# A change to a kernel

A Trainium2 kernel in raw Bass. Each change is traced through the code before it is run; then its result is given, and at the end why.

## The inputs

From the reference program:

~~~python
kernel_name = 'mk_xattn_ffn_d2_seqx_r4_353de1'
~~~

The reference program's inputs, by name, type and shape:

~~~text
x: float32 [8, 256, 512]
ctx_2048: float32 [8, 256, 512]
L0_xattn_theta_w: float32 [128, 256]
L0_xattn_theta_b: float32 [128]
L0_xattn_phi_w: float32 [128, 256]
L0_xattn_phi_b: float32 [128]
L0_xattn_g_w: float32 [128, 256]
L0_xattn_g_b: float32 [128]
L0_xattn_ln_gamma: float32 [128, 512]
L0_xattn_ln_beta: float32 [128, 512]
L0_xattn_out_w: float32 [256, 128]
L0_xattn_out_b: float32 [256]
L0_ffn_w_gating: float32 [2, 512, 2048]
L0_ffn_w_linear: float32 [2048, 512]
L1_xattn_gamma: float32 []
L1_ffn_gate_w: float32 [8, 512]
L1_ffn_gate_b: float32 [8]
L1_ffn_bias: float32 [8]
L1_ffn_w1: float32 [8, 352, 512]
L1_ffn_b1: float32 [8, 352]
L1_ffn_w2: float32 [8, 512, 352]
L1_ffn_b2: float32 [8, 512]
~~~

## The kernel

This version passes the check below. Parts that the changes do not touch are left out, as marked.

~~~python
import math
from contextlib import ExitStack
from dataclasses import dataclass
import concourse.bass as bass
from concourse import mybir
F32 = mybir.dt.float32
BF16 = mybir.dt.bfloat16
F8 = mybir.dt.float8e4
U32 = mybir.dt.uint32
ALU = mybir.AluOpType
ACT = mybir.ActivationFunctionType
AX = mybir.AxisListType
P = 128
# ... lines 14 to 22 left out
def wait_apart(eng, *counts):
    for sem, value in counts:
        wait(eng, sem, value)
    eng.nop(nofuse=True)
class Room:
    def __init__(self, *areas):
        self.areas, self.at = areas, [0] * len(areas)
    def take(self, shape, dt=F32):
        count = math.prod(shape[1:])
        words = -(-count * (2 if dt == BF16 else 4) // 32) * 8
        k = next(k for k, area in enumerate(self.areas) if self.at[k] + words <= area.shape[1])
# ... lines 34 to 51 left out
class Banks:
    def __init__(self, nc, st, D):
        def ps(name, shape):
            return st.enter_context(nc.psum_tensor("ps_" + name, shape, F32))
        self.R = [ps(f"r{k}", [P, D]) for k in range(2)]
# ... lines 57 to 59 left out
def latent_attention(nc, block, banks, G, late, early, X, ident_b, ones_f, mean_f, neg_half, x_in, ctx_in, w, load_ffn, fill, constants, const_ok, B, S, D, L, st):
    DC = S // P
    TC = D // P
    if True:
        def sb(name, shape, dt=F32):
            return early.take(shape, dt)
        def kept(name, shape, dt=F32):
            return late.take(shape, dt)
        def sem(name):
            return st.enter_context(nc.semaphore("l0_" + name))
# ... lines 70 to 100 left out
        R, ST, PV, SM = banks.R, banks.ST, banks.PV, banks.SM
# ... lines 102 to 279 left out
        def _(act):
            act.preload_act_table_set("natural_log_exp_and_others")
            for k, name in enumerate(("theta_b", "phi_b", "g_b")):
# ... lines 283 to 334 left out
        def deviations(dve, n):
# ... lines 336 to 338 left out
            dve.tensor_tensor(dev[:, 0:1], tmv[:, 0:1], mu[:, :], ALU.subtract).then_inc(dev_ok, 1)
            dve.wait_ge(dev_ok, 3 * n - 1)
            dve.scalar_tensor_tensor(out=dev[:, 1:2], in0=dev[:, 0:1], scalar=dev[:, 0:1], in1=tmv[:, 1:2],
                                     op0=ALU.mult, op1=ALU.add).then_inc(dev_ok, 1)
# ... lines 343 to 345 left out
        def scaled(dve, n):
            dve.wait_ge(norm_in, 32)
            dve.wait_ge(dev_ok, 3 * n - 2)
            dve.scalar_tensor_tensor(out=txb[:, :], in0=txb[:, :], scalar=mu[:, 0:1], in1=gamma[:, :],
                                     op0=ALU.subtract, op1=ALU.mult).then_inc(t1_ok, 1)
        def shifted(dve, n):
            dve.wait_ge(trs_ok, n)
            dve.wait_ge(t1_ok, n)
            dve.scalar_tensor_tensor(out=txb[:, :], in0=txb[:, :], scalar=trs[:, 0:1], in1=beta[:, :],
                                     op0=ALU.mult, op1=ALU.add).then_inc(bet_ok, 1)
        def normalized(dve, i):
            dve.wait_ge(r0_ok, i)
            dve.tensor_tensor(sr[:, :], SM[:, :], r0[:, :], ALU.mult).then_inc(sr_ok, 1)
            dve.wait_ge(sr_ok, i)
            dve.scalar_tensor_tensor(out=rs[:, :], in0=sr[:, :], scalar=2.0, in1=r0[:, :],
                                     op0=ALU.subtract, op1=ALU.mult).then_inc(recip_ok, 1)
# ... lines 362 to 364 left out
            dve.scalar_tensor_tensor(out=tx[:, :], in0=PV[:, :], scalar=-1.0, in1=rs[:, :],
                                     op0=ALU.mult, op1=ALU.mult).then_inc(tx_ok, 1)
# ... lines 367 to 379 left out
        def _(dve):
# ... lines 381 to 393 left out
            def normal_rows(i):
# ... lines 395 to 397 left out
                for c in range(DC):
                    dve.tensor_scalar(xln[:, c, :], X[:, bass.ds(i * DC + c, 1), :], mv[:, c, 0:1], rstd[:, c:c + 1],
                                      ALU.subtract, ALU.mult).then_inc(ln_ok, 1)
            def low_x(i, par):
# ... lines 402 to 404 left out
                dve.tensor_tensor(xl[par][:, :, :], xln[:, :, :], xh[par][:, :, :], ALU.subtract).then_inc(xl_ok, 1)
# ... lines 406 to 409 left out
            def low_part(i, n, high, low):
                dve.wait_ge(high_ok, 2 * i + 1 + n)
                dve.scalar_tensor_tensor(out=low[:, :], in0=R[n][:, :], scalar=bias[:, n:n + 1], in1=high[:, :],
                                         op0=ALU.add, op1=ALU.subtract).then_inc(low_ok, 1)
            def step(i, par, half, now, back, back2, more):
# ... lines 415 to 417 left out
                for j in range(TC):
                    dve.wait_ge(a_ps, TC * i + j + 1)
                    dve.tensor_reduce(negm[:, j:j + 1], A[j % 2][:, :], AX.X, ALU.max, negate=True).then_inc(max_ok, 1)
# ... lines 421 to 424 left out
                dve.tensor_tensor(mhl[:, :, 1], negm[:, :], mhl[:, :, 0], ALU.subtract).then_inc(mlo_ok, 1)
# ... lines 426 to 480 left out
        def _(pool):
# ... lines 482 to 491 left out
            pool.tensor_tensor(wtl[:, :, :, :], wt[:, 1:3, :, :], wth[:, :, :, :], ALU.subtract).then_inc(wtl_ok, 1)
# ... lines 493 to 513 left out
            for k, part in enumerate((psa, psb)):
# ... lines 515 to 522 left out
class ExpertWeights:
    def __init__(self, sb, D, H, E):
        self.FC, self.HC, self.H, self.E, self.D = D // P, -(-H // P), H, E, D
        self.full = (self.HC - 1) * D
# ... lines 527 to 529 left out
class GroupOperands:
    G = 4
    def __init__(self, nc, st, banks, ident_b, neg_half, D, HC):
        G, FC = self.G, D // P
        def sb(name, shape, dt=F32):
            return st.enter_context(nc.sbuf_tensor("f0_" + name, shape, dt))
        def sem(name):
            return st.enter_context(nc.semaphore("f0_" + name))
# ... lines 538 to 558 left out
    def normal_rows(self, dve, X, g, rows):
        dve.wait_ge(self.rstd_ok, g + 1)
        wait(dve, self.xb_ok, g)
        for r in rows:
            dve.tensor_scalar(self.x8[:, r, :], X[:, bass.ds(g * self.G + r, 1), :], self.mv[:, r, 0:1], self.rstd[:, r:r + 1],
                              ALU.subtract, ALU.mult, saturate=False).then_inc(self.x8_ok, 1)
# ... lines 565 to 586 left out
def gated_ffn(nc, block, banks, ops, last, st, X, wg8, wl8, w8_ok, fill, fill_spare, F, ctx_in, ident_f, neg_half, EW, w1, w2, w2b, D, HID, NT):
# ... lines 588 to 592 left out
    if True:
        def sb(name, shape, dt=F32):
            return st.enter_context(nc.sbuf_tensor("f0_" + name, shape, dt))
        def sem(name):
            return st.enter_context(nc.semaphore("f0_" + name))
        gate = [sb(f"gate{k}", [P, TOK], BF16) for k in range(2)]
        up = [sb(f"up{k}", [P, TOK], BF16) for k in range(2)]
# ... lines 600 to 608 left out
        s1_in, s2_in, hi_ok, lo1_ok, lo2_ok = (sem(n) for n in ("s1", "s2", "hi", "lo1", "lo2"))
        @block.sync
        def _(sp):
            for e in range(EW.E):
# ... lines 613 to 617 left out
                sp.dma_start(stage2[:, 0:EW.full], w2[e]).then_inc(s2_in, 16)
                for rows in (slice(0, EW.rest - 1), slice(EW.rest - 1, EW.rest)):
                    sp.dma_start(stage2[rows, EW.full:EW.full + D], w2b[e, rows]).then_inc(s2_in, 16)
# ... lines 621 to 715 left out
        def _(dve):
            def split(e, part):
                full, rest = slice(0, EW.full), slice(EW.full, EW.full + D)
# ... lines 719 to 721 left out
                if part == 1:
                    dve.wait_ge(hi_ok, 3 * e + 1)
                    dve.tensor_tensor(EW.w1[1][:, e, :], stage1[:, :], EW.w1[0][:, e, :], ALU.subtract).then_inc(lo1_ok, 1)
                for n, (rows, cols) in enumerate(((P, full), (EW.rest, rest))):
# ... lines 726 to 728 left out
                    if part == 3 + 2 * n:
                        dve.wait_ge(hi_ok, 3 * e + 2 + n)
                        dve.tensor_tensor(EW.w2[1][0:rows, e, cols], stage2[0:rows, cols], EW.w2[0][0:rows, e, cols], ALU.subtract)\
                            .then_inc(lo2_ok, 1)
            LATE = (1, 2, 3, 4, 5, 6, 9, 10, 12, 13, 14, 15)
            def group(g, more):
                wait(dve, y_ps, g * G)
                for m in range(HC):
# ... lines 737 to 740 left out
                    dve.tensor_tensor(prod[m % 2][:, :], gate[m % 2][:, :], up[m % 2][:, :], ALU.mult).then_inc(prod_ok, 1)
# ... lines 742 to 772 left out
                else:
                    for k in range(2 * F.TC):
                        dve.wait_ge(F.a_ps, k + 1)
                        dve.tensor_reduce(F.negm[:, 2 * (k % 2):2 * (k % 2) + 2, k // 2], TPF[:, :, :], AX.X, ALU.max, negate=True)\
# ... lines 777 to 804 left out
class FirstUnit:
    def __init__(self, nc, st, D, DH):
        HU, TC = P // DH, D // P
        def sb(name, shape, dt=F32):
            return st.enter_context(nc.sbuf_tensor("h_" + name, shape, dt))
        def sem(name):
            return st.enter_context(nc.semaphore("h_" + name))
# ... lines 812 to 825 left out
    def load_stack(self, sp, u, stack, parts, stack_ok):
        for h in range(self.HU):
            of_head = slice(self.DH * h, self.DH * h + self.DH)
            for r, (keys, queries) in enumerate(((0, 2), (1, 2), (0, 3))):
# ... lines 830 to 840 left out
    def queries(self, dve, X, u):
        dve.wait_ge(self.rstd_ok, u + 1)
        wait(dve, self.ql_ok, u)
        dve.tensor_scalar(self.qf[:, :], X[:, u, :], self.mv[:, 0:1], self.rstd[:, :], ALU.subtract, ALU.mult).then_inc(self.qf_ok, 1)
# ... lines 845 to 854 left out
    def low_keys(self, pool, parts, u):
        pool.wait_ge(self.kh_ok, u + 1)
        pool.tensor_tensor(parts[:, 1, :], self.kf[:, :], parts[:, 0, :], ALU.subtract).then_inc(self.kl_ok, 1)
    def low_queries(self, pool, parts, u):
        pool.wait_ge(self.qh_ok, u + 1)
        pool.tensor_tensor(parts[:, 3, :], self.qf[:, :], parts[:, 2, :], ALU.subtract).then_inc(self.ql_ok, 1)
# ... lines 861 to 864 left out
        self.R = R
# ... lines 866 to 881 left out
class ExpertTiles:
    YS = 8
    def __init__(self, nc, st, R, T, EW, ident_b, TILES, rooms):
        def sem(name):
            return st.enter_context(nc.semaphore("ex_" + name))
        self.R, self.T, self.TILES, self.ident_b = R, T, TILES, ident_b
        self.D, self.E, self.H, self.FC, self.HC = EW.D, EW.E, EW.H, EW.FC, EW.HC
# ... lines 889 to 921 left out
    def turn(self, pe, i):
        wait(pe, self.ht_ok, i - 1)
        for n, (part, made) in enumerate(((self.hh, self.hh_ok), (self.hl, self.hl_ok))):
# ... lines 925 to 954 left out
        for parts, one in ((self.hh, 1.0), (self.hl, 0.0)):
# ... lines 956 to 966 left out
    def low_parts(self, dve, i):
        dve.wait_ge(self.hh_ok, i + 1)
        wait(dve, self.ht_ps, i - 1)
        dve.tensor_tensor(self.hl[i % 2][:, 0:self.H], self.hf[i % 2][:, :], self.hh[i % 2][:, 0:self.H], ALU.subtract).then_inc(self.hl_ok, 1)
    def weighted(self, dve, i):
# ... lines 972 to 977 left out
        dve.tensor_scalar(self.y[i % self.YS][:, :], self.YP[i % 2][:, :], T.tags[i % T.TAGS][:, bass.ds(e + 1, 1)], None, ALU.mult)\
# ... lines 979 to 999 left out
def head_attention(nc, spent, F, T, X, R, ident_f, ones_f, neg_half, ctx_in, ctxt_in, gamma_in, b1, gate_w, gate_b, gate_bias, slots_x, cleared, out, out_rows, copied, EW, ident_b, D, DH, E, TILES):
# ... lines 1001 to 1003 left out
    NU = X.shape[1]
    STEPS = HU * TC
    CYCLES = STEPS // 2
    SCALE = float(DH) ** -0.5
# ... lines 1008 to 1014 left out
    BATCHES = [range(0, 4), range(4, 8), range(8, 11), range(11, 14), range(14, 15), range(15, 16)]
    SOONER = BATCHES[1][-1] + 1
    SOON = 8
    assert SOONER * 2 * P - E * (P - 1) > (SOON - 1) * P
    turn = {}
    for u in range(NU):
        for s in range(STEPS):
            if s == ROWS_AT:
                turn["mix", u] = len(turn)
            turn["scores", u, s] = len(turn)
        if u >= 2:
            turn["turned", u - 2] = len(turn)
    turn["mix", NU] = len(turn)
    turn["turned", NU - 2] = len(turn)
    turn["ranks", 3] = len(turn)
    turn["mix", NU + 1] = len(turn)
    turn["turned", NU - 1] = len(turn)
    turn["mix", NU + 2] = len(turn)
    turn["ranks", 4] = len(turn)
    turn["ranks", 5] = len(turn)
    for u in range(1, NU):
        turn["rows", u] = turn["mix", u - 1]
    for j in range(NU):
        turn["logits", j] = turn["mix", j + 3]
    for n in range(3):
        turn["ranks", n] = turn["mix", BATCHES[n][-1] + 4]
    def done(*key):
        return turn[key] + 1
    st = ExitStack()
    with st:
        def sb(name, shape, dt=F32):
            return st.enter_context(nc.sbuf_tensor("l1_" + name, shape, dt))
        def ps(name, shape, dt=F32):
            return st.enter_context(nc.psum_tensor("l1_" + name, shape, dt))
        def sem(name):
            return st.enter_context(nc.semaphore("l1_" + name))
        stack = [F.stack, sb("stack1", [P, 2, HU, D], BF16)]
        VT = [sb(f"vt{k}", [P, TC, P]) for k in range(2)]
        kf, qf = F.kf, F.qf
        parts = [F.parts, sb("parts1", [P, 4, D], BF16)]
        kh, kl, qh, ql = ([p[:, n] for p in parts] for n in range(4))
        negm = [F.negm, sb("negm1", [P, HU, TC])]
        mrow = [F.mrow, sb("mrow1", [HU * TC, P], BF16)]
        PT = [[T.room[:, (HU * r + h) * D:(HU * r + h + 1) * D] for h in range(HU)] for r in range(RING)]
        pvs = [sb(f"pvs{k}", [P, D]) for k in range(2)]
        sums, r0, sr = (sb(n, [P, D]) for n in ("sums", "r0", "sr"))
        gam, neg_gam = sb("gam", [P, 1]), sb("neg_gam", [P, 1])
        gw, gb = sb("gw", [P, FC, E]), sb("gb", [P, 2, E])
        rst6, rmv, rveps, rrstd = sb("rst6", [P, 6]), sb("rmv", [P, 2]), sb("rveps", [P, 1]), sb("rrstd", [P, 1])
        xn, xt = sb("xn", [P, D]), sb("xt", [P, FC, P])
        rows_kept = [sb(f"kept{k}", [P, R.width]) for k in range(KEPT)]
        kept = [r.bitcast(BF16) for r in rows_kept]
        score = sb("score", [P, NU, E])
        top = sb("top", [P, NU, 8])
        which, which_f = sb("which", [P, 4, 8], U32), sb("which_f", [P, NU, 2])
        pick = sb("pick", [P, 4, 2, E])
        both = sb("both", [P, 4, E], BF16)
        ranks, counts = sb("ranks", [P, 4, E]), sb("counts", [P, 4, E])
# ... lines 1073 to 1079 stand in the diff
        rest, shift, early_base = sb("rest", [P, E]), sb("shift", [P, E]), sb("early_base", [P, E])
        expert_f, skip_f, row_f = sb("expert_f", [P, TILES]), sb("skip_f", [P, TILES]), sb("row_f", [P, TILES])
        parity = sb("parity", [P, TILES + 1])
        turn_at = sb("turn_at", [P, TILES])
        weight, den = sb("weight", [P, 4, E]), sb("den", [P, 4])
# ... lines 1085 to 1090 stand in the diff
        soon_skipped = lower[:, 0:SOON, :]
        last_stack = stack[1][:, :, :, :].rearrange("p a h d -> p (a h d)")
        last_parts = parts[1][:, :, :].rearrange("p n d -> p (n d)")
        wide = last_stack.bitcast(F32)
        first_parts = parts[0][:, :, :].rearrange("p n d -> p (n d)").bitcast(F32)
        at = 8 * H
        def four(ap):
            return ap.rearrange("p (n m t) -> p n m t", n=2, t=P)
        tiles = ExpertTiles(nc, st, R, T, EW, ident_b, TILES, {
            "pre": [wide[:, k * H:(k + 1) * H] for k in range(2)],
            "hf": [wide[:, (2 + k) * H:(3 + k) * H] for k in range(2)],
            "hh": [last_stack[:, at + k * HW:at + (k + 1) * HW] for k in range(2)],
            "hl": [last_stack[:, at + 2 * HW:at + 3 * HW], last_parts[:, 0:HW]],
            "ht": [four(last_parts[:, (1 + 2 * k) * HW:(3 + 2 * k) * HW]) for k in range(2)],
            "y": [first_parts[:, 0:D], first_parts[:, D:2 * D], kf, qf, pvs[0], pvs[1], sums, r0],
            "HP": [A[0][:, k, :] for k in range(2)],
            "HT": [four(A[1][:, k, 0:HW].bitcast(BF16)) for k in range(2)],
            "YP": [PV, SM]})
        gam_ok, set_ok, kf_ok = sem("gam"), F.set_ok, F.kf_ok
        stack_ok = [F.stack_ok, sem("stack1")]
        vt_ok = [sem("vt0"), sem("vt1")]
        row_in = [F.row_in, sem("row1")]
        kh_ok, kl_ok, qh_ok, ql_ok, qf_ok = F.kh_ok, F.kl_ok, F.qh_ok, F.ql_ok, F.qf_ok
        a_ps, max_ok = F.a_ps, F.max_ok
        b_ps, b_ok = sem("bps"), sem("bok")
        pv_ps, sum_ps, pv_ok, sums_ok = (sem(n) for n in ("pvps", "sumps", "pv", "sums"))
        ln_ok, r0_ok, sr_ok, vr_ok, ng_ok = (sem(n) for n in ("ln", "r0", "sr", "vr", "ng"))
        tx_ok, res_ok = sem("tx"), sem("res")
        w_in, const_ok, start_ok = sem("w"), sem("const"), sem("start")
        rstat_ok, raggr_ok, rveps_ok, rrstd_ok, xn_ok = (sem(n) for n in ("rstat", "raggr", "rveps", "rrstd", "xn"))
        hi_ok, lo_ok, both_ok, slots_ok, step_ok = (sem(n) for n in ("hi", "lo", "both", "slots", "step"))
        over_ok, weight_ok, tag_ok, gates_ok, table_ok = sem("over"), sem("weight"), sem("tag"), sem("gates"), sem("table")
        ready_ok = sem("ready")
        sent = [sem(f"sent{k}") for k in range(KEPT)]
        block = st.enter_context(nc.Block())
        def weights_at(u, c, h):
            return PT[(TC * u + c) % RING][h]
        @block.sync
        def _(sp):
            sp.sem_clear(spent)
            sp.dma_start(gam[:, :], gamma_in.to_broadcast([P, 1])).then_inc(gam_ok, 16)
            def load_stack(u):
                sp.wait_ge(kl_ok, u + 1)
                sp.wait_ge(ql_ok, u + 1)
                if u >= 2:
                    sp.wait_ge(b_ok, done("scores", u - 2, STEPS - 1))
                F.load_stack(sp, u, stack[u % 2], parts[u % 2], stack_ok[u % 2])
            def load_values(u):
                wait(sp, pv_ps, TC * (u - 1))
                sp.dma_start(VT[u % 2][:, :, :], ctxt_in[:, u * TC:u * TC + TC, :]).then_inc(vt_ok[u % 2], 16)
            def place_rows(u):
                sp.wait_ge(b_ok, done("rows", u))
                F.place_rows(sp, stack[u % 2], mrow[u % 2], row_in[u % 2])
            def store_rows(j):
                sp.wait_ge(res_ok, j + 1)
                sp.dma_start(out_rows[:, j, :], X[:, j, :]).then_inc(copied[j // SOONER], 16)
            load_values(0)
# ... lines 1148 to 1153 left out
            sp.dma_start(gb[:, 0, :], gate_b.to_broadcast([P, E])).then_inc(w_in, 16)
            sp.dma_start(gb[:, 1, :], gate_bias.to_broadcast([P, E])).then_inc(w_in, 16)
# ... lines 1156 to 1166 left out
            for k in range(KEPT):
                sp.wait_ge(sent[k], 32 * ((SOONER - 1 - k) // KEPT + 1))
# ... lines 1169 to 1171 left out
            b1_wide = b1.to_broadcast([P, E * H]).rearrange("p (e h) -> p e h", e=E)
# ... lines 1173 to 1187 left out
        def _(pe):
# ... lines 1189 to 1209 left out
            def rank(n, t):
                N = len(BATCHES[n]) * E
                pe.wait_ge(both_ok, n + 1)
                chosen = both[:, 0:len(BATCHES[n]), :]
                pe.matmul(B[t % 2][:, RANKS:RANKS + N], before[:, :], chosen, start=True, stop=True)
                return pe.matmul(B[t % 2][:, COUNTS:COUNTS + N], ones_b[:, :], chosen, start=True, stop=True)
            def mix(u):
# ... lines 1217 to 1220 left out
                for n in range(3):
                    if turn["ranks", n] == t:
# ... lines 1223 to 1226 left out
            def last_rank(n):
                t = turn["ranks", n]
# ... lines 1229 to 1318 left out
        def _(act):
# ... lines 1320 to 1322 left out
            def ranks_out(n, t):
                N = len(BATCHES[n])
                wait(act, slots_ok, n)
                act.activation(ranks[:, 0:N, :], B[t % 2][:, RANKS:RANKS + N * E], ACT.Copy)
                return act.activation(counts[:, 0:N, :], B[t % 2][:, COUNTS:COUNTS + N * E], ACT.Copy)
            def mix_out(u):
                t = turn["mix", u]
                act.wait_ge(b_ps, t + 1)
                if 0 <= u - 3 < NU:
                    ins = act.activation(score[:, u - 3, :], B[t % 2][:, LOGITS:LOGITS + E], ACT.Copy)
                for n in range(3):
                    if turn["ranks", n] == t:
# ... lines 1335 to 1338 left out
            def last_ranks_out(n):
                t = turn["ranks", n]
                act.wait_ge(b_ps, t + 1)
                ranks_out(n, t).then_inc(b_ok, 1)
            def gate_weights(n):
                N = len(BATCHES[n])
                act.wait_ge(over_ok, n + 1)
                act.activation(weight[:, 0:N, :], weight[:, 0:N, :], ACT.Exp).then_inc(weight_ok, 1)
# ... lines 1347 to 1438 left out
        def _(dve):
            def maxima(u, j):
                if j == 0 and u >= 3:
                    dve.wait_ge(b_ok, done("rows", u - 2))
                for half in range(2):
                    dve.wait_ge(a_ps, 2 * (TC * u + j) + half + 1)
                    dve.tensor_reduce(negm[u % 2][:, 2 * half:2 * half + 2, j], A[half][:, :, :], AX.X, ALU.max, negate=True)\
                        .then_inc(max_ok, 1)
            def normalise(u):
                dve.wait_ge(sr_ok, u + 1)
                dve.wait_ge(vr_ok, u + 1)
                dve.scalar_tensor_tensor(out=pvs[u % 2][:, :], in0=sr[:, :], scalar=2.0, in1=pvs[u % 2][:, :],
                                         op0=ALU.subtract, op1=ALU.mult).then_inc(tx_ok, 1)
            def row_statistics(j):
                dve.wait_ge(res_ok, j + 1)
                wait(dve, rrstd_ok, j)
                dve.bn_stats(rst6[:, :], X[:, j, :]).then_inc(rstat_ok, 1)
                wait_apart(dve, (rstat_ok, j + 1), (xn_ok, j))
                dve.bn_aggr(rmv[:, :], rst6[:, :]).then_inc(raggr_ok, 1)
                dve.wait_ge(raggr_ok, j + 1)
                dve.tensor_scalar(rveps[:, :], rmv[:, 1:2], EPS, None, ALU.add).then_inc(rveps_ok, 1)
            def normal_rows(j):
                dve.wait_ge(rrstd_ok, j + 1)
                if j:
                    dve.wait_ge(b_ps, done("turned", j - 1))
                    dve.wait_ge(lo_ok, j)
                dve.tensor_scalar(xn[:, :], X[:, j, :], rmv[:, 0:1], rrstd[:, :], ALU.subtract, ALU.mult).then_inc(xn_ok, 1)
            steps = [0]
            def done_step(ins):
                steps[0] += 1
                ins.then_inc(step_ok, 1)
                dve.wait_ge(step_ok, steps[0])
            def across(ap, shape):
                return ap.to_broadcast(shape)
            def choose(n):
                js = BATCHES[n]
                N, lo, hi = len(js), js[0], js[-1] + 1
                dve.wait_ge(b_ok, done("logits", hi - 1))
                for side in range(2):
                    done_step(dve.tensor_tensor(score[:, lo:hi, :], score[:, lo:hi, :], across(gb[:, side:side + 1, :], [P, N, E]), ALU.add))
                for j in js:
                    ins = dve.max(top[:, j, :], score[:, j, :])
                done_step(ins)
                for k, j in enumerate(js):
                    ins = dve.max_index(which[:, k, :], top[:, j, :], score[:, j, :])
                done_step(ins)
                done_step(dve.tensor_copy(which_f[:, lo:hi, :], which[:, 0:N, 0:2]))
                for k in range(2):
                    ins = dve.tensor_tensor(pick[:, 0:N, k, :], across(numbers[:, None, 0:E], [P, N, E]),
                                            across(which_f[:, lo:hi, k:k + 1], [P, N, E]), ALU.is_equal)
                done_step(ins)
                dve.tensor_tensor(both[:, 0:N, :], pick[:, 0:N, 0, :], pick[:, 0:N, 1, :], ALU.add).then_inc(both_ok, 1)
                dve.tensor_tensor(weight[:, 0:N, :], score[:, lo:hi, :], across(top[:, lo:hi, 0:1], [P, N, E]), ALU.subtract).then_inc(over_ok, 1)
            def gates(n):
                js = BATCHES[n]
                N = len(js)
                dve.wait_ge(weight_ok, n + 1)
                dve.wait_ge(both_ok, n + 1)
                done_step(dve.tensor_tensor(weight[:, 0:N, :], weight[:, 0:N, :], both[:, 0:N, :], ALU.mult))
                done_step(dve.tensor_reduce(den[:, 0:N], weight[:, 0:N, :], AX.X, ALU.add))
                done_step(dve.reciprocal(den[:, 0:N], den[:, 0:N]))
                for k, j in enumerate(js):
                    if j >= KEPT:
                        dve.wait_ge(sent[j % KEPT], 32 * (j // KEPT))
                    ins = dve.tensor_scalar(rows_kept[j % KEPT][:, R.tag_at + 1:R.tag_at + R.tag], weight[:, k, :], den[:, k:k + 1], None, ALU.mult)
                ins.then_inc(gates_ok, 1)
            def place_batch(n):
# ... lines 1506 to 1514 stand in the diff
                done_step(dve.tensor_reduce(slot_f[:, lo:hi, :], mine[:, 0:N, :, :], AX.X, ALU.add))
                dve.tensor_copy(R.slot[:, lo:hi, :], slot_f[:, lo:hi, :]).then_inc(slots_ok, 1)
            def counted_tiles(to, counts, limit):
                done_step(dve.scalar_tensor_tensor(out=over[:, :, 0:limit], in0=across(numbers[:, None, 0:limit], [P, E, limit]), scalar=float(P),
                                                   in1=across(counts[:, :, None], [P, E, limit]), op0=ALU.mult, op1=ALU.is_lt))
                done_step(dve.tensor_reduce(to[:, :], over[:, :, 0:limit], AX.X, ALU.add))
            def ends_of(each):
                done_step(dve.tensor_tensor(lower[:, :, :], tri[:, :, :], across(each[:, None, :], [P, E, E]), ALU.mult))
                done_step(dve.tensor_reduce(base[:, :], lower[:, :, :], AX.X, ALU.add))
                done_step(dve.tensor_tensor(end[:, :], base[:, :], each[:, :], ALU.add))
            def fill_table(lo, hi, gone_by, left_out, skips, shift_all):
                N = hi - lo
                done_step(dve.tensor_tensor(gone_by, across(numbers[:, 0:N, None], [P, N, E]), across(end[:, None, :], [P, N, E]), ALU.is_ge))
                done_step(dve.tensor_tensor(left_out, gone_by, across(skips[:, None, :], [P, N, E]), ALU.mult))
                dve.tensor_reduce(expert_f[:, lo:hi], gone_by, AX.X, ALU.add)
                done_step(dve.tensor_reduce(skip_f[:, lo:hi], left_out, AX.X, ALU.add))
                dve.tensor_scalar(R.expert[:, lo:hi], expert_f[:, lo:hi], float(E - 1), None, ALU.min)
                done_step(dve.scalar_tensor_tensor(out=row_f[:, lo:hi], in0=expert_f[:, lo:hi], scalar=float(R.capacity // P), in1=numbers[:, 0:N],
                                                   op0=ALU.mult, op1=ALU.add))
                done_step(dve.scalar_tensor_tensor(out=row_f[:, lo:hi], in0=row_f[:, lo:hi], scalar=shift_all, in1=skip_f[:, lo:hi],
# ... lines 1535 to 1558 stand in the diff
                dve.tensor_copy(ht, from_ps).then_inc(tiles.ht_ok, 1)
            F.statistics(dve, X, 2)
            for j in range(EARLY):
                maxima(1, j)
            dve.wait_ge(gam_ok, 16)
            dve.tensor_scalar(neg_gam[:, :], gam[:, :], -1.0, None, ALU.mult).then_inc(ng_ok, 1)
            F.queries(dve, X, 2)
            for u in range(NU):
                if u + 1 < NU:
                    maxima(u + 1, 2)
                if u == 3:
                    dve.wait_ge(const_ok, 7 + KEPT)
# ... lines 1571 to 1577 stand in the diff
                    maxima(u + 1, 3)
                if u == NU - 1:
                    first_table()
                if u >= 2:
                    normal_rows(u - 2)
                if u + 3 < NU:
                    F.statistics(dve, X, u + 3)
                if u + 2 < NU:
                    maxima(u + 2, 0)
                if u:
                    normalise(u - 1)
                if u + 2 < NU:
                    maxima(u + 2, 1)
                if u + 3 < NU:
                    F.queries(dve, X, u + 3)
                for n in range(3):
                    if u == BATCHES[n][-1] + 3:
                        choose(n)
                    if u == BATCHES[n][-1] + 4:
                        gates(n)
                        place_batch(n)
                        if n == 1:
                            sooner_counts()
            row_statistics(NU - 2)
            normal_rows(NU - 2)
            dve.wait_ge(b_ps, done("scores", NU - 1, STEPS - 1))
            tiles.edges(dve)
            dve.wait_ge(table_ok, 1)
            tiles.bias(dve, 0)
            choose(3)
            normalise(NU - 1)
            tiles.bias(dve, 1)
            tiles.low_parts(dve, 0)
            gates(3)
            row_statistics(NU - 1)
            place_batch(3)
            normal_rows(NU - 1)
            tiles.bias(dve, 2)
            tiles.low_parts(dve, 1)
            tiles.weighted(dve, 0)
            choose(4)
            tiles.bias(dve, 3)
            tiles.low_parts(dve, 2)
            gates(4)
            tiles.weighted(dve, 1)
            place_batch(4)
            choose(5)
            tiles.bias(dve, 4)
            tiles.low_parts(dve, 3)
            gates(5)
            place_batch(5)
            tiles.weighted(dve, 2)
            tiles.bias(dve, 5)
            tiles.low_parts(dve, 4)
            last_table()
            tiles.weighted(dve, 3)
            dve.wait_ge(table_ok, 2)
# ... lines 1635 to 1643 left out
        def _(pool):
# ... lines 1645 to 1656 left out
            def with_reciprocals(u):
# ... lines 1658 to 1660 left out
                pool.tensor_tensor(sr[:, :], sums[:, :], r0[:, :], ALU.mult).then_inc(sr_ok, 1)
                pool.wait_ge(pv_ok, u + 1)
                pool.tensor_tensor(pvs[u % 2][:, :], pvs[u % 2][:, :], r0[:, :], ALU.mult).then_inc(vr_ok, 1)
# ... lines 1664 to 1670 left out
            def low_rows(j):
                pool.wait_ge(hi_ok, j + 1)
                pool.tensor_tensor(kept[j % KEPT][:, D:2 * D], xn[:, :], kept[j % KEPT][:, 0:D], ALU.subtract).then_inc(lo_ok, 1)
                pool.iota(rows_kept[j % KEPT][:, R.tag_at:R.tag_at + 1].bitcast(U32), pattern=[[0, 1]], base=j * P, channel_multiplier=1).then_inc(tag_ok, 1)
# ... lines 1675 to 1681 left out
            def send(n, js):
                for j in js:
# ... lines 1684 to 1686 left out
            def between(u, part):
                if u in sent_in:
                    n, js = sent_in[u][0], sent_in[u][1:]
                    if part < len(js):
                        for k in range(2):
                            scatter(n, js[part], k)
# ... lines 1693 to 1701 left out
            pool.iota(numbers[:, :], pattern=[[1, 64]], base=0, channel_multiplier=0,
# ... lines 1703 to 1705 left out
            pool.memset(early[:, E:E + 1], 0.0).then_inc(const_ok, 1)
            pool.iota(parity[:, :], pattern=[[16, (TILES + 1) // 2], [0, 2]], base=0, channel_multiplier=0,
                      allow_small_or_imprecise_dtypes=True).then_inc(const_ok, 1)
            pool.wait_ge(const_ok, 5 + KEPT)
            pool.affine_select(out=before[:, :], in_=ones_b[:, :], compare_op=ALU.is_gt, fill=0.0, base=0,
                               pattern=[[1, P]], channel_multiplier=-1).then_inc(const_ok, 1)
            pool.affine_select(out=tri[:, :, :], in_=tri[:, :, :], compare_op=ALU.is_gt, fill=0.0, base=0,
                               pattern=[[1, E], [-1, E]], channel_multiplier=0).then_inc(const_ok, 1)
            for u in range(NU):
# ... lines 1715 to 1718 left out
                if u == 8:
                    pool.wait_ge(cleared, CLEARS)
# ... lines 1721 to 1740 left out
            pool.wait_ge(copied[0], 16 * SOONER)
# ... lines 1742 to 1748 left out
            for i in range(2, TILES):
                if i == SOON:
                    pool.wait_ge(copied[1], 16 * (NU - SOONER))
# ... lines 1752 to 1754 left out
            tiles.landed(pool, TILES - 1)
def program(nc, t, out):
    B, S, D = t["x"].shape
    L = t["out_w"].shape[0]
    NT = B * S // P
    with ExitStack() as st:
        def sb(name, shape, dt=F32):
            return st.enter_context(nc.sbuf_tensor(name, shape, dt))
        X = sb("X", [P, NT, D])
        ident_b = sb("ident_b", [P, P], BF16)
        ident_f = sb("ident_f", [P, P])
        ones_f = sb("ones_f", [P, P])
        mean_f = sb("mean_f", [P, P])
        neg_half = sb("neg_half", [P, 16])
        HID = t["w_linear"].shape[0]
        E = t["w1"].shape[0]
        H = t["b1"].shape[1] // E
        TILES = 2 * NT + E - 1
        CAP = NT * P
        R = Routing(sb("slot", [P, NT, 2], U32), sb("expert", [P, TILES], U32), sb("row", [P, TILES], U32), sb("ready", [P, TILES], U32),
                    CAP, D, E)
        SLOTS = E * CAP + E * P - P
        SPARE = E - 1
        assert E == NB and (FILL * (NB - 1) + REST * NB) * P == E * CAP
        slots_x = nc.dram_tensor("slots_x", [SLOTS, R.width], F32).ap()
        cleared = st.enter_context(nc.semaphore("cleared"))
        copied = [st.enter_context(nc.semaphore(f"copied{k}")) for k in range(2)]
        f8 = ExitStack()
        wg8 = f8.enter_context(nc.sbuf_tensor("wg8", [P, D // P, 2 * HID], F8, side="right"))
        empty = f8.enter_context(nc.sbuf_tensor("empty", [P, 2, R.width], F32, side="right"))
        wl8 = f8.enter_context(nc.sbuf_tensor("wl8", [P, HID // P, D], F8, side="right"))
        w8_ok = st.enter_context(nc.semaphore("w8_ok"))
        ctxt_rows = t["ctx_t"].rearrange("u (c p) r -> p (u c) r", p=P)
        x_rows = t["x"].rearrange("b (c p) d -> p (b c) d", p=P)
        ctx_rows = t["ctx"].rearrange("b (c p) d -> p (b c) d", p=P)
        zeroed = st.enter_context(nc.semaphore("zeroed"))
        const_ok = st.enter_context(nc.semaphore("const_ok"))
        def constants(pool):
            pool.memset(ident_b[:, :], 0.0).then_inc(zeroed, 1)
            pool.memset(ident_f[:, :], 0.0).then_inc(zeroed, 1)
            pool.memset(ones_f[:, :], 1.0).then_inc(const_ok, 1)
            pool.memset(mean_f[:, :], 1.0 / P).then_inc(const_ok, 1)
            pool.memset(neg_half[:, :], -0.5).then_inc(const_ok, 1)
            pool.wait_ge(zeroed, 2)
            for m in (ident_b, ident_f):
                pool.affine_select(out=m[:, :], in_=m[:, :], compare_op=ALU.not_equal, fill=1.0, base=0,
                                   pattern=[[-1, P]], channel_multiplier=1).then_inc(const_ok, 1)
            pool.memset(empty[:, :, :], 0.0).then_inc(zeroed, 1)
            pool.wait_ge(zeroed, 3)
            for k in range(2):
                pool.iota(empty[:, k, R.tag_at:R.tag_at + 1].bitcast(U32), pattern=[[0, 1]], base=(NT + k) * P, channel_multiplier=1)\
                    .then_inc(const_ok, 1)
            pool.wait_ge(const_ok, 7)
        def fill(sp, first, tiles):
            part = slots_x[bass.ds(first * P, tiles * P), :].rearrange("(i p) d -> p i d", p=P)
            sp.dma_start(part, empty[:, 0:1, :].to_broadcast(part.shape)).then_inc(cleared, 16)
        def fill_spare(sp):
# ... lines 1812 to 1818 stand in the diff
        EW = ExpertWeights(sb, D, H, E)
        first = ExitStack()
        F = FirstUnit(nc, first, D, 32)
        late = Room(EW.w1[0][:, 2:E, :].rearrange("p e k -> p (e k)").bitcast(F32))
        early = Room(*(part[:, :, :].rearrange("p e k -> p (e k)").bitcast(F32) for part in (EW.w1[1], EW.w2[0], EW.w2[1])))
        two = ExitStack()
        banks = Banks(nc, two, D)
        ops = GroupOperands(nc, two, banks, ident_b, neg_half, D, HID // P)
        block = two.enter_context(nc.Block())
        last = latent_attention(nc, block, banks, ops, late, early, X, ident_b, ones_f, mean_f, neg_half, x_rows, ctx_rows, t,
                                       load_ffn, fill, constants, const_ok, B, S, D, L, two)
        spent = gated_ffn(nc, block, banks, ops, last, two, X, wg8, wl8, w8_ok, fill, fill_spare, F, ctx_rows, ident_f, neg_half, EW, t["w1"], t["w2"], t["w2b"], D, HID, NT)
        two.close()
        f8.close()
        T = FirstTiles(nc, first, F, R, D, H, E)
        head_attention(nc, spent, F, T, X, R, ident_f, ones_f, neg_half, ctx_rows, ctxt_rows, t["attn_gamma"], t["b1"], t["gate_w"], t["gate_b"], t["gate_bias"],
                       slots_x, cleared, out, out[0:NT * P, :].rearrange("(j p) d -> p j d", p=P), copied, EW, ident_b, D, 32, E, TILES)
        first.close()
def lay_out(inputs):
    import numpy as np
    a = {k: np.asarray(v) for k, v in inputs.items()}
    L0, F0, L1 = "L0_xattn_", "L0_ffn_", "L1_ffn_"
    E, H, D = a[L1 + "w1"].shape
    full = (H - 1) // 128 * 128
    w1, w2 = (a[L1 + n].transpose(0, 2, 1) for n in ("w1", "w2"))
    laid = {
        "x": a["x"], "ctx": a["ctx_2048"], "ctx_t": a["ctx_2048"].reshape(-1, 128, a["x"].shape[2]).transpose(0, 2, 1),
        "theta_w": a[L0 + "theta_w"].T, "phi_w": a[L0 + "phi_w"].T, "g_w": a[L0 + "g_w"].T, "out_w": a[L0 + "out_w"].T,
        "theta_b": a[L0 + "theta_b"][:, None], "phi_b": a[L0 + "phi_b"][:, None], "g_b": a[L0 + "g_b"][:, None],
        "out_b": a[L0 + "out_b"].reshape(2, -1).T,
        "ln_gamma": a[L0 + "ln_gamma"], "ln_beta": a[L0 + "ln_beta"],
        "w_gating": a[F0 + "w_gating"].transpose(1, 0, 2).reshape(-1, 128, 2 * a[F0 + "w_gating"].shape[2]).transpose(1, 0, 2), "w_linear": a[F0 + "w_linear"],
        "attn_gamma": a["L1_xattn_gamma"].reshape(1, 1),
        "gate_w": a[L1 + "gate_w"].T, "gate_b": a[L1 + "gate_b"].reshape(1, -1), "gate_bias": a[L1 + "bias"].reshape(1, -1),
        "w1": w1.reshape(E, D // 128, 128, H).transpose(0, 2, 1, 3).reshape(E, 128, -1), "b1": a[L1 + "b1"].reshape(1, -1),
        "w2": w2[:, :full].reshape(E, -1, 128, D).transpose(0, 2, 1, 3).reshape(E, 128, -1),
        "w2b": np.concatenate((w2[:, full:], a[L1 + "b2"][:, None]), axis=1),
    }
    return {k: np.ascontiguousarray(v) for k, v in laid.items()}
def build(nc, laid):
    t = {k: nc.dram_tensor(f"in_{k}", v.shape, mybir.dt.from_np(v.dtype), kind="ExternalInput").ap() for k, v in laid.items()}
    rows = laid["x"].size // laid["x"].shape[2]
    out = nc.dram_tensor("out_0", [rows + 2 * P, laid["x"].shape[2]], F32, kind="ExternalOutput").ap()
    program(nc, t, out)
def kernel(**inputs):
    import concourse.bacc as bacc
    from concourse.bass_utils import run_bass_kernel_spmd
    laid = lay_out(inputs)
    nc = bacc.Bacc("TRN2", target_bir_lowering=False, num_devices=1)
    build(nc, laid)
    r = run_bass_kernel_spmd(nc, [{f"in_{k}": v for k, v in laid.items()}], core_ids=[0])
    x = inputs["x"]
    return r.results[0]["out_0"][:x.shape[0] * x.shape[1]].reshape(x.shape)
~~~

## The check

Each version is built for the chip and then run in the instruction-level simulator with its race detector on. The run must end, and the outputs must be finite and agree with the reference within bounds. A version can fail by a data race, a semaphore race, a deadlock, NaN or inf, wrong values, a read of memory that it has not written, or a refusal by the build. The simulator fills memory that was never written with NaN and refuses most reads of bytes that still belong to an earlier tile.

## Change 1, to the kernel above

~~~diff
--- before.py
+++ after.py
@@ -1073,7 +1073,7 @@
         place, mine, slot_f = sb("place", [P, 4, E]), sb("mine", [P, 4, 2, E]), sb("slot_f", [P, NU, 2])
         before, ones_b = sb("before", [P, P], BF16), sb("ones_b", [P, P], BF16)
         numbers, tri = sb("numbers", [P, 64]), sb("tri", [P, E, E])
-        start, carry = sb("start", [P, E]), sb("carry", [P, E])
+        start = sb("start", [P, E])
         over, tiles, lower = sb("over", [P, E, NU]), sb("tiles", [P, E]), sb("lower", [P, E, E])
         base, end = sb("base", [P, E]), sb("end", [P, E])
         early, full = sb("early", [P, E + 1]), sb("full", [P, E])
@@ -1085,6 +1085,9 @@
         A = [ps(f"a{k}", [P, 2, D]) for k in range(2)]
         B = [ps(f"b{k}", [P, D]) for k in range(2)]
         PV, SM = ps("pv", [P, D]), ps("sm", [P, D])
+        spare = mine[:, :, :, :].rearrange("p a b e -> p (a b e)")
+        first_row, last_row, ext_step = spare[:, 0:E + 1], spare[:, 16:16 + E + 1], spare[:, 32:32 + E]
+        first_slot, last_slot, apart = spare[:, 40:40 + E], spare[:, 48:48 + E], spare[:, 56:57]
         H, HW = b1.shape[1] // E, EW.HC * P
         passed, skipped = (T.room[:, (H + k * TILES) * E:(H + (k + 1) * TILES) * E].rearrange("p (t e) -> p t e", e=E) for k in range(2))
         soon_passed = over[:, :, :].rearrange("p e n -> p (e n)")[:, 0:SOON * E].rearrange("p (t e) -> p t e", e=E)
@@ -1506,9 +1509,10 @@
                 js = BATCHES[n]
                 N, lo, hi = len(js), js[0], js[-1] + 1
                 dve.wait_ge(b_ok, done("ranks", n))
-                for k in range(N):
-                    dve.tensor_tensor(place[:, k, :], ranks[:, k, :], carry[:, :], ALU.add)
-                    done_step(dve.tensor_tensor(carry[:, :], carry[:, :], counts[:, k, :], ALU.add))
+                for k, j in enumerate(js):
+                    so_far = score[:, j - 1, :] if j else start[:, :]
+                    dve.tensor_tensor(place[:, k, :], ranks[:, k, :], so_far, ALU.add)
+                    done_step(dve.tensor_tensor(score[:, j, :], so_far, counts[:, k, :], ALU.add))
                 for k in range(2):
                     ins = dve.tensor_tensor(mine[:, 0:N, k, :], pick[:, 0:N, k, :], place[:, 0:N, :], ALU.mult)
                 done_step(ins)
@@ -1535,24 +1539,49 @@
                                                    op0=ALU.add, op1=ALU.subtract))
                 dve.tensor_scalar(R.row[:, lo:hi], row_f[:, lo:hi], float(P), None, ALU.mult).then_inc(table_ok, 1)
                 first = max(lo, 1)
+                for ext, to in ((first_row, row_f), (last_row, skip_f)):
+                    done_step(dve.tensor_tensor(ext_step[:, :], ext[:, 1:E + 1], ext[:, 0:E], ALU.subtract))
+                    done_step(dve.tensor_tensor(left_out, gone_by, across(ext_step[:, None, :], [P, N, E]), ALU.mult))
+                    done_step(dve.tensor_reduce(to[:, lo:hi], left_out, AX.X, ALU.add))
+                done_step(dve.tensor_tensor(apart[:, :], first_row[:, 0:1], last_row[:, 0:1], ALU.subtract))
+                done_step(dve.scalar_tensor_tensor(out=row_f[:, lo + 1:hi], in0=row_f[:, lo + 1:hi], scalar=apart[:, 0:1], in1=skip_f[:, lo:hi - 1],
+                                                   op0=ALU.add, op1=ALU.is_ge))
                 done_step(dve.tensor_tensor(turn_at[:, first:hi], expert_f[:, first:hi], expert_f[:, first - 1:hi - 1], ALU.not_equal))
+                done_step(dve.tensor_tensor(turn_at[:, lo + 1:hi], turn_at[:, lo + 1:hi], row_f[:, lo + 1:hi], ALU.mult))
                 dve.scalar_tensor_tensor(out=R.ready[:, first:hi], in0=turn_at[:, first:hi], scalar=16.0, in1=parity[:, first - 1:hi - 1],
                                          op0=ALU.mult, op1=ALU.add).then_inc(ready_ok, 1)
+            def rows_at_ends(n, first_slots, last_slots):
+                counted = over[:, :, 0:n].rearrange("p e n -> p n e")
+                for bound, op, to, past in ((first_slots, ALU.is_lt, first_row, -1.0), (last_slots, ALU.is_le, last_row, 0.0)):
+                    done_step(dve.tensor_tensor(counted, score[:, 0:n, :], across(bound[:, None, :], [P, n, E]), op))
+                    done_step(dve.tensor_reduce(to[:, 0:E], over[:, :, 0:n], AX.X, ALU.add))
+                    done_step(dve.memset(to[:, E:E + 1], past))
+            def slots_of(to, number):
+                done_step(dve.scalar_tensor_tensor(out=to[:, :], in0=number, scalar=float(P), in1=start[:, :], op0=ALU.mult, op1=ALU.add))
             def sooner_counts():
-                done_step(dve.scalar_tensor_tensor(out=early_base[:, :], in0=carry[:, :], scalar=float(P - 1), in1=start[:, :],
+                done_step(dve.scalar_tensor_tensor(out=early_base[:, :], in0=score[:, SOONER - 1, :], scalar=float(P - 1), in1=start[:, :],
                                                    op0=ALU.subtract, op1=ALU.subtract))
             def first_table():
                 counted_tiles(full, early_base, SOONER * P // P)
                 ends_of(full)
                 done_step(dve.tensor_scalar(early[:, 0:E], base[:, :], -1.0, float(SOON), ALU.mult, ALU.add))
                 done_step(dve.scalar_tensor_tensor(out=early[:, 0:E], in0=early[:, 0:E], scalar=0.0, in1=full[:, :], op0=ALU.max, op1=ALU.min))
+                slots_of(last_slot, early[:, 0:E])
+                done_step(dve.tensor_scalar(last_slot[:, :], last_slot[:, :], float(P), None, ALU.subtract))
+                done_step(dve.tensor_scalar(first_slot[:, :], start[:, :], float(P), None, ALU.add))
+                rows_at_ends(SOONER, first_slot, last_slot)
                 fill_table(0, SOON, soon_passed, soon_skipped, full, 0.0)
             def last_table():
-                done_step(dve.tensor_tensor(base[:, :], carry[:, :], start[:, :], ALU.subtract))
+                done_step(dve.tensor_tensor(base[:, :], score[:, NU - 1, :], start[:, :], ALU.subtract))
                 counted_tiles(full, base, NU)
                 done_step(dve.tensor_tensor(rest[:, :], full[:, :], early[:, 0:E], ALU.subtract))
                 done_step(dve.tensor_tensor(shift[:, :], full[:, :], early[:, 1:E + 1], ALU.subtract))
                 ends_of(rest)
+                slots_of(last_slot, full[:, :])
+                done_step(dve.tensor_scalar(last_slot[:, :], last_slot[:, :], float(P), None, ALU.subtract))
+                slots_of(first_slot, early[:, 0:E])
+                done_step(dve.tensor_scalar(first_slot[:, :], first_slot[:, :], float(P), None, ALU.add))
+                rows_at_ends(NU, first_slot, last_slot)
                 fill_table(SOON, TILES, passed[:, 0:TILES - SOON, :], skipped[:, 0:TILES - SOON, :], shift, early[:, 0:1])
             def turned_hidden(i):
                 ht, from_ps = tiles.turned(dve, i)
@@ -1571,7 +1600,6 @@
                     dve.wait_ge(w_in, 48)
                     dve.tensor_scalar(start[:, :], numbers[:, 0:E], float(R.capacity), None, ALU.mult).then_inc(start_ok, 1)
                     dve.wait_ge(start_ok, 1)
-                    done_step(dve.tensor_copy(carry[:, :], start[:, :]))
                 if u >= 2:
                     row_statistics(u - 2)
                 if u + 1 < NU:
@@ -1812,7 +1840,7 @@
             part = slots_x[E * CAP:SLOTS, :].rearrange("(i p) d -> p i d", p=P)
             for k in range(2):
                 of_kind = part[:, k:SPARE:2, :]
-                sp.dma_start(of_kind, empty[:, k:k + 1, :].to_broadcast(of_kind.shape)).then_inc(cleared, 16)
+                sp.dma_start(of_kind, empty[:, 1 - k:2 - k, :].to_broadcast(of_kind.shape)).then_inc(cleared, 16)
         def load_ffn(pool):
             pool.dma_start(wg8[:, :, :], t["w_gating"]).then_inc(w8_ok, 16)
             pool.dma_start(wl8[:, :, :], t["w_linear"].rearrange("(m p) d -> p m d", p=P)).then_inc(w8_ok, 16)
~~~

### Trace

1. The diff in order.
- Hunk 1 drops the SBUF tensor `carry` [P, E].
- Hunk 2 names views of `mine` as `first_row`, `last_row`, `ext_step`, `first_slot`, `last_slot` and `apart`.
- Hunk 3 makes `place_batch` keep the running count in `score[:, j, :]`.
- Hunk 4 adds a row comparison to `fill_table` that thins `turn_at`, adds `rows_at_ends` and `slots_of`, and feeds both tables.
- Hunk 5 drops the copy of `start` into `carry`.
- Hunk 6 swaps which `empty` block fills the even and odd spare tiles.

2. Extents of the views. `mine` is [P, 4, 2, E]. With eight experts (`dve.max` fills an 8-wide `top`, and the `SOON` assertion bounds E at 9) that is 64 floats. The views take 0:9, 16:25, 32:40, 40:48, 48:56 and 56:57. None overlap and all lie inside 64. The line that gives NB its value is left out, but 8 is consistent with E == NB and the steps 40, 48, 56. SBUF shrinks by one small tensor, so no space sum is needed.

3. Does scratch in `mine` collide with a live `mine`? `place_batch(2)` runs at u = 10 + 4 = 14. `first_table` runs at u = 15, before any batch at the tail. `place_batch(3)` comes after the loop. `last_table` runs after `place_batch(5)`. Inside `place_batch` the read of `mine` is a `done_step`. The last scratch reader, the comparison using `apart`, is a `done_step` too. The lifetimes are disjoint.

4. Is `score[:, j, :]` still wanted as a logit when it is overwritten? `choose(n)` reads it for max, max_index and the `weight` subtraction with `over_ok`. `gates(n)` then waits `weight_ok` n+1, and the scalar engine gives that only after `over_ok` n+1. `place_batch(n)` follows `gates(n)` in every place: loop, 3, 4, 5. The scalar engine writes `score[:, u - 3, :]`; column j is awaited by `b_ok` before `choose`, and later columns are other bytes. The overwrite is safe.

5. The carry chain. j = 0 uses `start`; j = 4 (batch 1) reads `score[:, 3, :]`, j = 8 reads column 7, j = 15 reads column 14. Each column was written in a `done_step` of an earlier trip. `start` was made at u = 3 and awaited by `start_ok`; `place_batch(0)` is at u = 7. `sooner_counts` reads column 7 right after `place_batch(1)`. `last_table` reads column 15. These equal the old `carry` values.

6. Scratch `over` and `lower`. `rows_at_ends` writes `over[:, :, 0:n]` with n = 8 or 16, inside NU = 16, after `counted_tiles` and before `fill_table` writes `soon_passed`, which aliases `over`. `soon_skipped` aliases `lower`, last read by `ends_of`. The new loop rewrites `left_out` while `gone_by` stays whole. Every one of these is a `done_step`.

7. `row_f` is overwritten while `R.row` is computed from it with only `table_ok` incremented. Is this a write after read that nothing orders? Between them stand two `done_step` instructions on the same engine, each waited to completion. The Trainium skill's PSUM page calls the VectorE queue strict FIFO, and the passing kernel's `place` write already depends on a later instruction's `step_ok`. The read has finished before the overwrite.

8. Meaning of the ends. `score[j]` is the slot just past batch j. `first_row[e]` counts j with `score[j] < start + (early+1)*P`, which is the batch holding the last slot of the expert's first tile. `last_row[e]` counts `score[j] <= start + (full-1)*P`, the batch holding the first slot of its last tile. In the soon table the first slot bound is start + P and the last uses `early`, equal to `full` for any expert finished within the eight tiles. These are the ends that meet at a turn.

9. The lookup. The sum of `gone_by * ext_step` telescopes to ext[expert] - ext[0]. Adding `apart` = first[0] - last[0] makes the test first[this] >= last[previous]. An expert without tiles is skipped by the telescoping. `row_f[:, lo + 1:hi]` against `skip_f[:, lo:hi - 1]` has 7 and then 30 columns on both sides. Tile 8 keeps the old rule, since the multiply starts at lo + 1 = 9. For lo = 0, `turn_at[1:8]` is fully written before the multiply.

10. What does a dropped turn allow? `ready` is 16*((i-1)//2), plus 16 on a turn, so without it tile i may run beside tile i-1. The skill's DMA page warns that accumulates on the same bytes lose additions. Tokens of the two tiles collide only in a shared batch. Since an expert's slots rise with j, first[this] < last[previous] excludes every shared token.

11. Padding slots carry tags NT*P + p. Could two padded neighbours collide there? If the next expert's first tile is padded, all 16 scores lie below its bound and `first_row` is 16. A nonempty last tile starts in batch 15 or earlier, so the turn stays. If the next tile is full, it has no padding.

12. Past the last expert, `first_row[E]` = -1 is below any `last_row`, so the first spare tile no longer waits. A padded last real tile has `empty[:, 0]` tags. The spare row is E*CAP/P + k - sum(rest), so the first spare is index 0, filled now from `empty[:, 1]`: different rows. Spare 1 uses `empty[:, 0]`, two tiles after the last real one. The ordering of i against i-2 is in left-out lines, but alternating spares 0 and 2 already needed it. Without hunk 6 this place would race; with it, it closes.

13. Operands. All new instructions are on VectorE in SBUF, fp32, from partition 0; `apart` is a [P, 1] scalar written by the step before. The memsets write one fp32 column. Integers up to about 16 K plus multiples of P are exact in fp32, below the 2^24 the VectorE page gives. Waits added are only `step_ok` self-counts, so no cycle arises.

14. Weighing: no fault was found. The riskiest access is the accumulate of the first spare tile beside the padded last real tile, closed by `empty[:, 1 - k:2 - k, :]`, and next the overlap of expert neighbours, closed by the `is_ge` test. The residual doubt is the unseen i-2 wait. The forecast is a pass.

Verdict before the run: it passes the check (chance of passing: 84 in 100).

### Result

The version passed the check. It also gave the right result on a Trainium2 chip.

## Why change 1 passed

A near version failed with a data race:

~~~text
RaceCondition: Single-core race (core 0)
READ(out_0) without proper synchronization with prior op WRITE(out_0) that updates ex_added0 to 304, but this READ only waited on ex_added0 >= 288. Both are SDMA packets (numbered per (queue, engine) ring, over the whole run, in the order their producers registered them): prior is packet #70 on SWDGE queue 0 (qPoolDynamic) engine 15; current is packet #71 on SWDGE queue 0 (qPoolDynamic) engine 15: same ring (engine 15), but no packet from #70 up to (not including) #71 carries DMB, and a bit on the later packet itself orders nothing before it. Remedy: DMB on the earlier packet (or one between t [cut]
[cut]
~~~

From that version to this one:

~~~diff
--- before.py
+++ after.py
@@ -1841,5 +1841,5 @@
             for k in range(2):
                 of_kind = part[:, k:SPARE:2, :]
-                sp.dma_start(of_kind, empty[:, k:k + 1, :].to_broadcast(of_kind.shape)).then_inc(cleared, 16)
+                sp.dma_start(of_kind, empty[:, 1 - k:2 - k, :].to_broadcast(of_kind.shape)).then_inc(cleared, 16)
         def load_ffn(pool):
             pool.dma_start(wg8[:, :, :], t["w_gating"]).then_inc(w8_ok, 16)
~~~

The weak place is the first spare tile. The new `ALU.is_ge` test multiplies `turn_at`, so, tile 8 apart, a tile keeps its extra 16 only if its expert's first tile may share rows with the previous expert's last. Past the last expert the table holds `past` = -1.0, so the test drops that wait. Yet the last real tile may be padded, and `fill` tags padding from `empty[:, 0:1, :]`, rows NT*P + p of `out`.

The near version filled spare 0 from that same block. Its message fits: 304 is 19 increments of 16, reached by tile 36 on the even semaphore. Tile 37 takes `parity` at index 36, 16 * 18 = 288, without the 16 of a turn. Its accumulate could read `out_0` before tile 36's write landed. That these tiles are the padded last real one and the first spare is likely; the message names no tile.

Here `empty[:, 1 - k:2 - k, :]` gives spare 0 the other tag block, so the two touch different rows. The base kernel used the old blocks safely because the change of expert kept the wait.

The message and the Trainium skill's page on DMA agree: sharing a ring does not by itself order a read behind an earlier write; for an accumulate that may touch the same rows, the page's cure is to wait for the earlier one's semaphore.

The trace in hindsight. The forecast was right. Step 12 decided it: it found that the -1 entry removes the first spare tile's wait, that a padded last tile carries the `empty[:, 0]` tags, and that the swap separates the rows. It also predicted the race without the swap, which the near run confirms.

Step 12 left the ordering of tile i against i-2 on left-out lines, and step 2 inferred eight experts. The pass shows no race there in the simulator for these inputs, and the chip run gave the right result; routing with another number of real tiles is not run.

To carry over. When a change removes a wait between accumulating DMAs because their real rows are disjoint, also check the padding and spare tiles: neighbours that may now overlap in time must carry different destination tags.
